# A change to a kernel

A Trainium2 kernel in raw Bass. Each change is traced through the code before it is run; then its result is given, and at the end why.

## The inputs

The reference program's inputs, by name, type and shape:

~~~text
x: float32 [16, 128, 256]
ctx_1024: float32 [16, 128, 256]
g_xattn: float32 [1]
g_ffn: float32 [1]
L0_xattn_ln_g: float32 [256]
L0_xattn_ln_b: float32 [256]
L0_xattn_cln_g: float32 [256]
L0_xattn_cln_b: float32 [256]
L0_xattn_Wq: float32 [256, 1024]
L0_xattn_Wkv: float32 [256, 128]
L0_xattn_Wo: float32 [1024, 256]
L0_xattn_Wff1: float32 [256, 2048]
L0_xattn_Wff2: float32 [1024, 256]
L0_ffn_gate_w: float32 [8, 256]
L0_ffn_up_w: float32 [8, 256, 256]
L0_ffn_up_b: float32 [8, 256]
L0_ffn_down_w: float32 [8, 256, 256]
L0_ffn_down_b: float32 [8, 256]
L0_ffn_sh_up_w: float32 [256, 256]
L0_ffn_sh_up_b: float32 [256]
L0_ffn_sh_down_w: float32 [256, 256]
L0_ffn_sh_down_b: float32 [256]
~~~

## The kernel

This version passes the check below. Parts that the changes do not touch are left out, as marked.

~~~python
from contextlib import ExitStack
import numpy as np
import concourse.bass as bass
from concourse import mybir
F32 = mybir.dt.float32
F32R = mybir.dt.float32r
I32 = mybir.dt.int32
ALU = mybir.AluOpType
ACT = mybir.ActivationFunctionType
AX = mybir.AxisListType
P = 128
NB, D = 16, 256
H, DH = 16, 64
FF = 1024
NE, HID = 8, 256
KT = D // P
NG = NB // 2
GT = 2 * P
NU = 8
NFF = FF // P
EPS = 1e-5
NEWTON = 3
LN_STEPS = 9 + 3 * NEWTON
RSQRT_GUESS = 0x5F3759DF
WO_T = H * DH // P
NEXT = ["K", "V", "QP0", "QP1"]
MIX_PRO = ["TXc", "TXx"] + NEXT
MIX_MID = ["FF0", "QP2", "FF1", "FF2", "QP3", "FF3", "FF4", "X1T", "FF5", "GL", "TXc", "FF6", "FF7",
           "TXx"] + NEXT
MIX_FIRST = [n for n in MIX_MID if n not in ("X1T", "GL")]
MIX_LAST = [n for n in MIX_MID if n not in ["TXc", "TXx"] + NEXT] + ["RK"]
def mix_index(name, g, first, last):
    if g is None:
        return MIX_PRO.index(name)
    if first:
        return len(MIX_PRO) + MIX_FIRST.index(name)
    base = len(MIX_PRO) + len(MIX_FIRST) - len(MIX_MID)
    return g * len(MIX_MID) + (base + (MIX_LAST if last else MIX_MID).index(name))
def ln_base(call):
    return call * LN_STEPS
def mix_bank(name, g, first, last):
    if g is None or first:
        return mix_index(name, g, first, last) % 3
    return (len(MIX_PRO) + len(MIX_FIRST) + (MIX_LAST if last else MIX_MID).index(name)) % 3
CHUNKS_A = ["wkv", "wq0", "wq1", "ff1_0", "ff2_0", "wo_0", "ff1_1", "ff1_2", "ff2_1", "wo_1", "ff1_3"]
EARLY = 6
CHUNK_SLOT = {0: [6], 1: [7], 2: [8], 3: [9], 4: [10]}
LO_ON_POOL = (2, 4, 5, 6, 7, 8, 9, 10)
NSTAGE = 4
NCA = len(CHUNKS_A)
NPOS = NE + 1
STEPS = 4
ST = 4 * P
TPS = ST // P
TILES = 2 * NB + NE - 1
WINDOW = 4
NWIN = (TILES + 1) // WINDOW
SHIFT = 3
assert (TILES - 3) % WINDOW == 0
NTOK = NB * P
REGION = NTOK + P
PAD_ROW = NE * REGION
NPAD = NE - 1
IDLE_ROW = PAD_ROW + NPAD * P
ROW = D + 2 * NE
AHEAD = 2 * GT + P
NTAB = 44
ROUTE_STEPS = 10
USE_X1T, USE_GL = 0, 1
USE_DOWN = [2, 4, 6, 8]
NUSE = 10
RING = 8
def program(nc, x, ctx_in, g_xattn, g_ffn, ln_g, ln_b, cln_g, cln_b, Wq, Wkv, Wo, Wff1, Wff2,
            gate_w, up_w, up_b, down_w, down_b, sh_up_w, sh_up_b, sh_down_w, sh_down_b, out):
    stack = ExitStack()
    with stack:
        def sb(name, shape, dt=F32):
            return stack.enter_context(nc.sbuf_tensor(name, shape, dt))
        def sem(name):
            return stack.enter_context(nc.semaphore(name))
# ... lines 81 to 92 left out
        ones, before = gate_t[:, 4 * NE:4 * NE + P], gate_t[:, 4 * NE + P:4 * NE + 2 * P]
# ... lines 94 to 97 left out
        NROW = 4 + NE + 1 + NE
# ... lines 99 to 103 left out
        norm_probs = sb("norm_probs", [P, 2, 1024])
# ... lines 105 to 137 left out
        def route(width, dt=F32):
            at = next(place_at)
            for _ in range(width // 2 - 1):
                next(place_at)
            t = routing[:, at:at + width]
            return t if dt == F32 else t.bitcast(dt)
# ... lines 144 to 160 left out
        def pairs(rows, k):
            return rows[:, :, D:ROW].rearrange("p t (e k) -> p t e k", k=2)[:, :, :, k:k + 1].rearrange(
                "p t e k -> p t (e k)")
# ... lines 164 to 193 left out
        slot_rows = nc.dram_tensor("slot_rows", (IDLE_ROW + 4 * P, ROW), F32).ap()
        bias_rows = nc.dram_tensor("bias_rows", (2, 2 * NE + 1, D), F32).ap()
        out_rows = out.rearrange("b p d -> (b p) d")
        bank = [stack.enter_context(nc.psum_tensor(f"bank{i}", [P, 512], F32)) for i in range(8)]
# ... lines 198 to 208 left out
        ring_hi_done = sem("ring_hi_done")
        ring_ready = sem("ring_ready")
# ... lines 211 to 279 left out
        y_copied = sem("y_copied")
# ... lines 281 to 289 left out
        def buffer(n):
            if n < NCA:
                i = n % NSTAGE
                return (stage[:, i, :] if i < 2 else spare[:, 0:1024] if i == 2 else slow_stage), i
            i = (0, 1, 3, 0, 1, 3, 2, 0, 1)[n - NCA]
            return (stage[:, i, :] if i < 2 else pr.rearrange("p s h n -> p (s h n)") if i == 2
                    else slow_stage), i
        def tile_loop(eng, step):
            for t in range(-2, WINDOW + 2):
                step(t, t % 4, None)
            with eng.Fori(1, (TILES - 3) // WINDOW - 1) as i:
                for j in range(WINDOW):
                    step(i * WINDOW + (2 + j), (2 + j) % 4, (i, j))
            for t in range(TILES - 1 - WINDOW, TILES + 2):
                step(t, t % 4, None)
        def runs(t):
            return not isinstance(t, int) or 0 <= t < TILES
        def chunk_split(n):
            c, (src, _) = CHUNKS_A[n], buffer(n)
            i = int(c[-1])
            if c.startswith("wq"):
                return src, wq[0][:, i, :], wq[1][:, i, :]
            if c.startswith("ff1"):
                w = [t.rearrange("p k (h n) -> p (k h) n", h=2)[:, :, 256 * i:256 * i + 256] for t in wf1]
                return src.rearrange("p (k n) -> p k n", k=4), w[0], w[1]
            w = [t[:, 4 * i:4 * i + 4, :] for t in (wf2 if c.startswith("ff2") else wo)]
            return src.rearrange("p (k n) -> p k n", k=4), w[0], w[1]
        def expert_split(c):
            dst = shared if c == 0 else experts[:, (c - 1) * 2048:c * 2048].rearrange("p (m k n) -> p m k n", m=4, k=KT)
            return buffer(NCA + c)[0].rearrange("p (m k n) -> p m k n", m=2, k=KT), dst
        def chunk_loads(n):
            s, _ = buffer(n)
            if n >= NCA:
                c = n - NCA
                s = s.rearrange("p (m k n) -> p m k n", m=2, k=KT)
                pair = (sh_up_w, sh_down_w) if c == 0 else (up_w[c - 1], down_w[c - 1])
# ... lines 326 to 332 left out
            if name.startswith("ff1"):
                src = Wff1.rearrange("(k p) (h n) -> p k h n", p=P, h=2)[:, :, :, 256 * i:256 * i + 256]
                dst = s.rearrange("p (k h n) -> p k h n", k=KT, h=2)
                return [(dst[:, k], src[:, k]) for k in range(KT)]
            w = Wff2 if name.startswith("ff2") else Wo
            return [(s.rearrange("p (k n) -> p k n", k=4), w.rearrange("(k p) n -> p k n", p=P)[:, 4 * i:4 * i + 4, :])]
        def stage_value(n):
            return 16 * sum(len(chunk_loads(m)) for m in range(n + 1) if buffer(m)[1] == buffer(n)[1])
        def landed(eng, n):
            eng.wait_ge(stage_full[buffer(n)[1]], stage_value(n))
        def split(eng, n):
            eng.wait_ge(chunk_split_done[n] if n < NCA else ring_ready, 1 if n < NCA else n - NCA + 1)
        def halves(bank_ap, two):
            return bank_ap[:, :].rearrange("p (a n) -> p a n", a=two)
        @block.sync
        def _(sp):
            def load_x(g):
                sp.dma_start(xs[:, 2 * g:2 * g + 2, :], x[2 * g:2 * g + 2].rearrange("b p d -> p b d")
                             ).then_inc(x_in[g], 16)
            def load_ctx(g):
                if g > 0:
                    sp.wait_ge(cnorm_done, g)
                sp.dma_start(ct[:, :, :], ctx_in[2 * g:2 * g + 2].rearrange("b p d -> p b d")
                             ).then_inc(ctx_loaded, 16)
            def load_chunk(n):
                buf = buffer(n)[1]
                before = [m for m in range(n) if buffer(m)[1] == buf]
                if before:
                    split(sp, before[-1])
                for dst, src in chunk_loads(n):
                    sp.dma_start(dst, src).then_inc(stage_full[buf], 16)
            load_ctx(0)
            load_x(0)
            for n in range(NCA):
                load_chunk(n)
                if n == EARLY - 1:
# ... lines 369 to 378 left out
            for c in range(3):
                load_chunk(NCA + c)
            for g in range(3, NG):
                load_ctx(g)
# ... lines 383 to 397 left out
            for c in range(3, 6):
                load_chunk(NCA + c)
            sp.wait_ge(pT_filled, NG * NU)
            load_chunk(NCA + 6)
            load_chunk(NCA + 7)
            sp.wait_ge(wo_done, NG * NU)
            for a in range(2):
                sp.dma_start(brow[a:a + 1, :].bitcast(F32),
                             bias_rows[a, 0:2 * NE].rearrange("(o r) d -> o (r d)", o=1)).then_inc(brow_in, 16)
            load_chunk(NCA + 8)
            def store_tiles(j):
                sp.wait_ge(dn_freed, USE_DOWN[j] + 2)
                sp.dma_start(out[2 + TPS * j:2 + TPS * j + TPS].rearrange("b p d -> p b d"), xs[:, TPS * j:TPS * j + TPS, :]
                             ).then_inc(written, 16)
            def load_tile(t, slot_of):
                packed = sp.value_load(tile_row[0:1, bass.ds(t, 1)], min_val=0, max_val=(IDLE_ROW // P) * 16 - 1)
                unit = sp.snap(packed >> 4)
                sp.dma_start(rows_g[:, slot_of, :], by_tile[bass.ds(unit, 1), :, 0:D].rearrange("a p n -> p (a n)")
                             ).then_inc(gathered[slot_of], 16)
                sp.dma_start(meta[:, bass.ds(t, 1), :].rearrange("p a n -> p (a n)"),
                             pairs_by_tile[bass.ds(unit, 1), :, bass.ds(packed & (NE - 1), 1), :].rearrange("a p e k -> p (a e k)")
                             ).then_inc(gathered[slot_of], 16)
# ... lines 420 to 437 left out
        def _(pool):
# ... lines 439 to 442 left out
            pool.dma_start(dbrow[0:1, :], sh_down_b.rearrange("(a n) -> a n", a=1)).then_inc(dbrow_in, 16)
            pool.dma_start(dbrow[1:NPOS, :], down_b).then_inc(dbrow_in, 16)
            pool.memset(ones.bitcast(F32), 1.0)
            pool.memset(chosen.bitcast(F32), 0.0)
# ... lines 447 to 456 left out
            def split_lo(n):
                src, hi, lo = chunk_split(n)
                pool.wait_ge(chunk_hi_done, n)
                pool.tensor_tensor(lo, src, hi.bitcast(F32), ALU.subtract).then_inc(chunk_split_done[n], 1)
            def transposed_lo(dst, count, ready):
                pool.wait_ge(tfh_done, count)
                pool.tensor_tensor(dst[1][:, :, :], tf[:, :, :], dst[0][:, :, :].bitcast(F32), ALU.subtract
                                   ).then_inc(ready, 1)
            def expert_lo(c):
                src, dst = expert_split(c)
                pool.wait_ge(ring_hi_done, c + 1)
                for m in range(2):
                    done = pool.tensor_tensor(dst[:, 2 * m + 1], src[:, m], dst[:, 2 * m].bitcast(F32), ALU.subtract)
                done.then_inc(ring_ready, 1)
            def send(rows, k):
                pool.indirect_dma_start(slot_rows[:, :], bass.IndirectOffsetOnAxis(ap=slot[:, k:k + 1], axis=0),
                                        rows[:, k // 2, :], None).then_inc(routed, 16)
            def iteration(g, first=False, last=False):
                for s in range(NU):
# ... lines 476 to 481 left out
                    pool.tensor_tensor(uT[1][:, s % 2, :], uf[:, :], uT[0][:, s % 2, :].bitcast(F32),
                                       ALU.subtract).then_inc(u_ready, 1)
                    if s == 0 and not first:
                        pool.wait_ge(slots_done, g)
# ... lines 486 to 513 left out
                    if s == 6 and last:
                        expert_lo(0)
                    if s == 7 and last:
                        expert_lo(1)
                    if first:
                        for n in CHUNK_SLOT.get(s, []):
                            split_lo(n)
                if not last:
                    transposed_lo(xnT, g * 2 + 4, xnT_ready)
                if first:
                    pool.memset(xrow[:, :, D:ROW], 0.0).then_inc(token_done, 1)
                    pool.wait_ge(token_done, 1)
                    pool.iota(tokens, [[P, 2], [0, NE]], base=0, channel_multiplier=1).then_inc(token_done, 1)
            split_lo(2)
            split_lo(4)
            split_lo(5)
            iteration(0, first=True)
            with pool.Fori(1, NG - 1) as g:
                iteration(g)
            iteration(NG - 1, last=True)
            expert_lo(2)
            expert_lo(3)
            pool.wait_ge(pads_stored, 16 * (NE + 1 + NPAD))
            pool.wait_ge(slots_done, NG)
            pool.wait_ge(row_copied, NG)
            pool.wait_ge(token_done, NG + 1)
            for k in range(4):
                send(xrow, k)
            for i in range(4):
                r = slice(32 * i, 32 * i + 32)
                pool.dma_start(out[0, r, :], pad_row[r, 0:D]).then_inc(y_added[i], 16)
            pool.wait_ge(slots_done, NG + 1)
            for k in range(4):
                send(xrow_last, k)
            pool.wait_ge(written, 16 * TPS)
            for t in range(TILES):
                pool.wait_ge(y_copied, t + 1)
                if t >= 1:
                    due = pool.value_load(turn[0:1, t:t + 1], min_val=0, max_val=16)
                if t >= 3:
                    pool.wait_ge(y_added[(t - 3) % 4], 16 * ((t - 3) // 4) + 32)
                if t >= 2:
                    pool.wait_ge(y_added[(t - 2) % 4], due + (16 * ((t - 2) // 4) + 16))
                if t >= 1:
                    pool.wait_ge(y_added[(t - 1) % 4], due + (16 * ((t - 1) // 4) + 16))
                else:
                    for i in range(4):
                        pool.wait_ge(y_added[i], 16)
                pool.sem_inc(send_steps, 1)
                at = (t % RING) * D
                pool.indirect_dma_start(out_rows, bass.IndirectOffsetOnAxis(ap=meta[:, t, 0:1].bitcast(I32), axis=0),
                                        ys[:, at:at + D], None, compute_op=ALU.add).then_inc(y_added[t % 4], 16)
            for i in range(4):
                pool.wait_ge(y_added[i], 16 * len(range(i, TILES, 4)) + 16)
        @block.scalar
        def _(act):
            for i, v in enumerate((ln_g, ln_b, cln_g, cln_b, sh_up_b)):
                act.dma_start(rows[i:i + 1, :], v.rearrange("(a n) -> a n", a=1)).then_inc(rows_in, 16)
            act.dma_start(rows[5:5 + NE, :], up_b).then_inc(rows_in, 16)
            act.dma_start(rows[5 + NE:NROW, :], gate_w).then_inc(rows_in, 16)
            for i, v in enumerate((g_xattn, g_ffn)):
                act.dma_start(gates_in[:, i:i + 1], v.rearrange("(a n) -> a n", a=1).broadcast_to((P, 1))
                              ).then_inc(gates_loaded, 16)
            def transposed_hi(name, g, first, last, dst):
                act.wait_ge(mix_freed, mix_index(name, g, first, last) + 1)
                act.activation(dst[:, :, :], tf[:, :, :], ACT.Copy).then_inc(tfh_done, 1)
            def keys_values_hi(g, first, last):
                b = mix_ps[mix_bank("K", g, first, last)]
# ... lines 582 to 592 left out
            def queries_hi(pair, g, first, last):
                b = mix_ps[mix_bank(f"QP{pair}", g, first, last)]
                act.wait_ge(mix_filled, mix_index(f"QP{pair}", g, first, last) + 1)
                act.activation(q[0][:, 2 * pair:2 * pair + 2, :], halves(b, 2), ACT.Copy).then_inc(qh_done, 1)
            def attended_hi(u, very_first):
                act.wait_ge(pv_filled, u + 1)
                if not very_first:
                    act.wait_ge(wo_done, u)
                v = pv_ps[:, :].rearrange("p (m a n) -> p m a n", m=2, a=2)
                for a in range(2):
                    r = slice(DH * a, DH * a + DH)
                    done = act.activation(oT[0][r, :, :], v[r, :, a, :], ACT.Copy)
                done.then_inc(oh_done, 1)
            def probs_hi(u, very_first):
                act.wait_ge(pT_filled, u + 1)
                if not very_first:
                    act.wait_ge(pv_filled, u)
                act.activation(pT[0][:, :], t_ps[:, :], ACT.Copy).then_inc(pTh_done, 1)
# ... lines 611 to 664 left out
            def x1_hi(g, b):
                act.activation(xmT[0][:, :, bass.ds(g * GT, GT)], halves(b, KT), ACT.Copy).then_inc(xmh_done, 1)
            def second_exp(g):
                act.wait_ge(gap_done, g + 1)
                act.activation(second, gap, ACT.Exp).then_inc(gexp_done, 1)
            def expert_hi(c):
                src, dst = expert_split(c)
                landed(act, NCA + c)
                act.activation(dst[:, 0::2], src, ACT.Copy).then_inc(ring_hi_done, 1)
            def split_hi(n):
                src, hi, _ = chunk_split(n)
                landed(act, n)
                act.activation(hi, src, ACT.Copy).then_inc(chunk_hi_done, 1)
            split_hi(1)
            split_hi(2)
# ... lines 680 to 694 left out
            def hidden_hi(step):
                for m in range(KT):
                    act.wait_ge(up_filled, step * KT + m + 1)
                    if step > 0:
                        act.wait_ge(h_ready, step * KT + m - KT + 1)
                    act.activation(hf[:, m, :], up_ps[2 * (step % 2) + m][:, :], ACT.Silu, bias=cols[:, m, 4:5]
                                   ).then_inc(silu_done, 1)
                    act.wait_ge(silu_done, step * KT + m + 1)
                    if m == 0 and step >= 2:
                        act.wait_ge(dn_filled, USE_DOWN[step - 2] + 2)
                    act.activation(hh[:, step % 2, 0, m, :], hf[:, m, :], ACT.Copy).then_inc(hh_done, 1)
# ... lines 706 to 722 left out
            def tile_step(t, c, loop):
                if runs(t):
                    act.wait_ge(tile_up_filled, t + 1)
                    if not (isinstance(t, int) and t < 2):
                        act.wait_ge(hT_filled, t - 1)
                    act.activation(hs[:, c % 2, :], bank[2 + c % 2][:, 0:HID], ACT.Silu).then_inc(tile_silu_done, 1)
                if runs(t + 2):
                    act.wait_ge(gT_filled, t + 3)
                    act.activation(xg[0][:, c % 2], halves(bank[c % 2], 4)[:, 0:2, :], ACT.Copy).then_inc(xgh_done, 1)
                if runs(t - 1):
                    act.wait_ge(hT_filled, t)
                    if not (isinstance(t, int) and t < 3):
                        act.wait_ge(tile_down_filled, t - 2)
                    act.activation(hsT[0][(c + 1) % 2][:, :, :], halves(bank[4 + (c + 1) % 2], 4)[:, 0:2, :], ACT.Copy
                                   ).then_inc(hTh_done, 1)
            tile_loop(act, tile_step)
        @block.vector
        def _(dve):
            def norm_step(call, k, lo, hi, g_ctx, g_x, g_x1, after):
# ... lines 742 to 747 left out
                if k < 3:
# ... lines 749 to 754 left out
                    else:
                        done = dve.memset(rt[:, c], 0.0)
                elif k == 3:
                    dve.tensor_tensor(mean[:, c], bn[:, c, 1], bn[:, c, 4], ALU.add)
                    dve.tensor_tensor(rt[:, c], bn[:, c, 1], bn[:, c, 4], ALU.subtract)
                    done = dve.tensor_tensor(var[:, c], bn[:, c, 2], bn[:, c, 5], ALU.add)
                elif k == 4:
                    done = dve.tensor_tensor(rt[:, c], rt[:, c], rt[:, c], ALU.mult)
                elif k == 5:
                    done = dve.scalar_tensor_tensor(var[:, c], rt[:, c], D / 4.0, var[:, c], ALU.mult, ALU.add)
                elif k == 6:
                    dve.tensor_scalar(mean[:, c], mean[:, c], 0.5, None, ALU.mult)
                    for at, a, b in ((slice(0, 2), 1.0, EPS), (slice(2, 4), 1.0 + EPS, EPS * EPS), (slice(4, 6), 1.0, EPS)):
                        if lo <= at.start < hi:
                            done = dve.tensor_scalar(var[:, at], var[:, at], a / D, b, ALU.mult, ALU.add)
                elif k == 7:
                    done = dve.tensor_scalar(rt[:, c].bitcast(I32), var[:, c].bitcast(I32), 1, None,
                                             ALU.logical_shift_right)
                elif k == 8:
                    done = dve.tensor_scalar(ry[:, c].bitcast(I32), rt[:, c].bitcast(I32), -1.0, float(RSQRT_GUESS),
                                             ALU.mult, ALU.add)
                elif k % 3 == 0:
                    done = dve.tensor_tensor(rt[:, c], ry[:, c], ry[:, c], ALU.mult)
                elif k % 3 == 1:
                    done = dve.scalar_tensor_tensor(rt[:, c], rt[:, c], -0.5, var[:, c], ALU.mult, ALU.mult)
                else:
                    done = dve.scalar_tensor_tensor(ry[:, c], rt[:, c], 1.5, ry[:, c], ALU.add, ALU.mult)
                done.then_inc(ln_step, 1)
            def norm_apply(call, tiles, dst, col, done):
                dve.wait_ge(ln_step, ln_base(call) + LN_STEPS)
                for i, t in enumerate(tiles):
                    last = dve.tensor_scalar(dst[:, i, :], t, mean[:, col + i:col + i + 1], ry[:, col + i:col + i + 1],
                                             ALU.subtract, ALU.mult)
                last.then_inc(done, 1)
            def x_tiles(g):
                return [xs[:, bass.ds(g * 2 + i, 1), :].rearrange("p a n -> p (a n)") for i in range(2)]
# ... lines 791 to 822 left out
            def queries_lo(pair, g, first, last, gn):
                b = mix_ps[mix_bank(f"QP{pair}", g, first, last)]
                dve.wait_ge(qh_done, gn * 4 + (pair + 1))
                dve.tensor_tensor(q[1][:, 2 * pair:2 * pair + 2, :], halves(b, 2),
                                  q[0][:, 2 * pair:2 * pair + 2, :].bitcast(F32), ALU.subtract).then_inc(mix_freed, 1)
            def early_lo(n):
                src, hi, lo = chunk_split(n)
                dve.wait_ge(chunk_hi_done, n)
                dve.tensor_tensor(lo, src, hi.bitcast(F32), ALU.subtract).then_inc(chunk_split_done[n], 1)
            for t in kz:
                last = dve.memset(t[:].bitcast(F32), 0.0)
# ... lines 834 to 855 left out
            for i, (name, dst, ready) in enumerate((("TXc", cnT, cnT_ready), ("TXx", xnT, xnT_ready))):
                transposed(name, None, False, False, 0)
                dve.wait_ge(tfh_done, i + 1)
                dve.tensor_tensor(dst[1], tf[:, :, :], dst[0].bitcast(F32), ALU.subtract).then_inc(ready, 1)
            early_lo(1)
            keys_values_lo(None, False, False, 0)
# ... lines 862 to 866 left out
            dve.wait_ge(gw_done, 1)
            dve.tensor_tensor(gw_t[:, 1], gate_cols, gw_t[:, 0].bitcast(F32), ALU.subtract).then_inc(gw_done, 1)
            dve.wait_ge(dbrow_in, 32)
            place = [t[:, 0, (NB - 2) * P:NB * P] for t in xmT]
# ... lines 871 to 877 left out
            def attended_lo(u):
                dve.wait_ge(oh_done, u + 1)
                v = pv_ps[:, :].rearrange("p (m a n) -> p m a n", m=2, a=2)
                for a in range(2):
                    r = slice(DH * a, DH * a + DH)
                    done = dve.tensor_tensor(oT[1][r, :, :], v[r, :, a, :], oT[0][r, :, :].bitcast(F32), ALU.subtract)
                done.then_inc(o_ready, 1)
            def x1_lo(g, b):
                at = bass.ds(g * GT, GT)
                dve.wait_ge(xmh_done, g + 1)
                return dve.tensor_tensor(xmT[1][:, :, at], halves(b, KT), xmT[0][:, :, at].bitcast(F32), ALU.subtract)
            def iteration(g, first=False, last=False):
                call = g + 1
                lo, hi = 4 if last else 0, 4 if first else 6
                at_step = 0
                def small_step():
                    nonlocal at_step
                    if at_step < LN_STEPS:
                        norm_step(call, at_step, lo, hi, None if last else g + 1, None if last else g + 1,
                                  None if first else g - 1, (xnorm_done, g + 1))
                    at_step += 1
                for s in range(NU + 2):
# ... lines 900 to 944 left out
                    if 1 <= s <= NU:
                        dve.wait_ge(pTh_done, u)
                        dve.tensor_tensor(pT[1][:, :], t_ps[:, :], pT[0][:, :].bitcast(F32), ALU.subtract
                                          ).then_inc(pT_ready, 1)
                    if s > 0:
# ... lines 950 to 1016 left out
            def take_logits(n, b):
                dve.wait_ge(lt_filled, n + 1)
                return dve.tensor_copy(lgt, b[:, GT:GT + 2 * NE].rearrange("p (t e) -> p t e", t=2))
            def best_logits(n):
                for t in range(2):
                    done = dve.max(top[:, t, :], lgt[:, t, :])
                done.then_inc(route_step, 1)
            def best_experts(n):
                dve.wait_ge(route_step, n * ROUTE_STEPS + 1)
                dve.tensor_tensor(gap, top[:, :, 1], top[:, :, 0], ALU.subtract).then_inc(gap_done, 1)
                for t in range(2):
                    done = dve.max_index(top_at[:, t, :], top[:, t, :], lgt[:, t, :])
                done.then_inc(route_step, 1)
            def expert_numbers(n):
                dve.wait_ge(route_step, n * ROUTE_STEPS + 2)
                dve.tensor_copy(top_e, top_at[:, :, 0:2]).then_inc(route_step, 1)
            def hot_choices(n):
                dve.wait_ge(route_step, n * ROUTE_STEPS + 3)
                dve.tensor_tensor(hot, top_e.unsqueeze(3).broadcast_to((P, 2, 2, NE)),
                                  iota_e.unsqueeze(1).unsqueeze(1).broadcast_to((P, 2, 2, NE)), ALU.is_equal
                                  ).then_inc(route_step, 1)
            def choose(n):
                dve.wait_ge(route_step, n * ROUTE_STEPS + 4)
                dve.tensor_tensor(chosen[:, 0:2 * NE].rearrange("p (t e) -> p t e", t=2), hot[:, :, 0, :], hot[:, :, 1, :],
                                  ALU.add).then_inc(chosen_done, 1)
            def choice_total(n):
                dve.wait_ge(gexp_done, n + 1)
                dve.tensor_scalar(total, second, 1.0, 1e-20, ALU.add, ALU.add).then_inc(route_step, 1)
            def choice_inverse(n):
                dve.wait_ge(route_step, n * ROUTE_STEPS + 5)
                dve.reciprocal(inverse, total).then_inc(route_step, 1)
            def choice_weights(n):
                dve.wait_ge(route_step, n * ROUTE_STEPS + 6)
                dve.tensor_scalar(weight[:, :, 0], inverse, gates[:, 1:2], None, ALU.mult)
                dve.scalar_tensor_tensor(weight[:, :, 1], second, gates[:, 1:2], inverse, ALU.mult, ALU.mult
                                         ).then_inc(route_step, 1)
            def weight_parts(n):
                dve.wait_ge(route_step, n * ROUTE_STEPS + 7)
                dve.tensor_tensor(weight8, weight.unsqueeze(3).broadcast_to((P, 2, 2, NE)), hot, ALU.mult
                                  ).then_inc(route_step, 1)
            def weight_sums(n, rows):
                dve.wait_ge(route_step, n * ROUTE_STEPS + 8)
                dve.tensor_tensor(pairs(rows, 1), weight8[:, :, 0, :], weight8[:, :, 1, :], ALU.add)
            def token_ranks(b):
                dve.tensor_tensor(rank, b[:, 0:2 * NE].rearrange("p (t e) -> p t e", t=2),
                                  taken.unsqueeze(1).broadcast_to((P, 2, NE)), ALU.add)
                return dve.tensor_copy(added, b[:, 2 * NE:3 * NE])
            def slot_parts(n):
                dve.tensor_tensor(taken, taken, added, ALU.add)
                dve.tensor_tensor(slots8, rank.unsqueeze(2).broadcast_to((P, 2, 2, NE)), hot, ALU.mult
                                  ).then_inc(route_step, 1)
            def slot_sums(n):
                dve.wait_ge(route_step, n * ROUTE_STEPS + 9)
                dve.tensor_reduce(slot_f, slots8, AX.X, ALU.add).then_inc(route_step, 1)
            def slot_numbers(n):
                dve.wait_ge(route_step, n * ROUTE_STEPS + 10)
                dve.tensor_copy(slot, slot_f.rearrange("p t c -> p (t c)")).then_inc(slots_done, 1)
            def residual(g):
                dve.wait_ge(wo_done, g * NU + NU)
                at = xs[:, bass.ds(g * 2, 2), :]
                dve.scalar_tensor_tensor(at, halves(out_ps, 2), gates[:, 0:1], at, ALU.mult, ALU.add
                                         ).then_inc(x1_done, 1)
# ... lines 1079 to 1086 left out
            def hidden_lo(step):
                for m in range(KT):
                    dve.wait_ge(hh_done, step * KT + m + 1)
                    dve.tensor_tensor(hh[:, step % 2, 1, m, :], hf[:, m, :], hh[:, step % 2, 0, m, :].bitcast(F32),
                                      ALU.subtract).then_inc(h_ready, 1)
            def add_shared(j):
                for pair in range(2):
                    use = USE_DOWN[j] + pair
                    at = xs[:, TPS * j + 2 * pair:TPS * j + 2 * pair + 2, :]
                    dve.wait_ge(dn_filled, use + 1)
                    dve.wait_ge(dn_freed, use)
                    dve.scalar_tensor_tensor(at, halves(dn_ps[use % 4], 2), gates[:, 1:2], at, ALU.mult, ALU.add
                                             ).then_inc(dn_freed, 1)
            links = 0
            def link(ins):
                nonlocal links
                links += 1
                ins.then_inc(table_step, 1)
                dve.wait_ge(table_step, links)
            def tables():
                link(dve.tensor_scalar(count_i.bitcast(I32), taken[0:1, :], P - 1.0, None, ALU.add))
                link(dve.tensor_scalar(count_t.bitcast(I32), count_i.bitcast(I32), 7, None, ALU.logical_shift_right))
                link(dve.scalar_tensor_tensor(ntiles, iota_e[0:1, :], -float(REGION // P), count_t.bitcast(I32),
                                              ALU.mult, ALU.add))
                link(dve.tensor_tensor(upto_n, upto, ntiles.unsqueeze(1).broadcast_to((1, NE, NE)), ALU.mult))
                link(dve.tensor_reduce(ends, upto_n, AX.X, ALU.add))
                ends_t = ends.unsqueeze(1).broadcast_to((1, NTAB, NE))
                link(dve.tensor_tensor(tile_cmp, iota_tile.unsqueeze(2).broadcast_to((1, NTAB, NE)), ends_t, ALU.is_ge))
                link(dve.tensor_reduce(tile_e, tile_cmp, AX.X, ALU.add))
                link(dve.tensor_tensor(tile_cmp, tile_cmp, ends_t, ALU.mult))
                link(dve.scalar_tensor_tensor(tile_unit, tile_e, float(REGION // P), iota_tile, ALU.mult, ALU.add))
                link(dve.tensor_reduce(tile_start, tile_cmp, AX.X, ALU.max))
                dve.tensor_scalar(tile_m, tile_e, NE - 1.0, None, ALU.min)
                link(dve.tensor_tensor(tile_unit, tile_unit, tile_start, ALU.subtract))
                dve.scalar_tensor_tensor(tile_row[:, 0:40], tile_unit[:, 0:40], 16.0, tile_m[:, 0:40], ALU.mult, ALU.add
                                         ).then_inc(tables_done, 1)
            def turn_table():
                n = TILES - 1
                link(dve.tensor_tensor(tile_new[:, 0:n], tile_e[:, 1:TILES], tile_e[:, 0:n], ALU.not_equal))
                link(dve.scalar_tensor_tensor(tile_new[:, 0:n], tile_e[:, 1:TILES], float(NE), tile_new[:, 0:n],
                                              ALU.is_lt, ALU.mult))
                dve.tensor_scalar(turn[:, 1:TILES], tile_new[:, 0:n], 16.0, None, ALU.mult)
                by_window = tile_m.rearrange("p (w k) -> p w k", k=WINDOW)
                link(dve.tensor_copy(pack, by_window[:, 0:NWIN, 0]))
                for k in range(1, WINDOW + 2):
                    link(dve.scalar_tensor_tensor(pack, by_window[:, k // WINDOW:k // WINDOW + NWIN, k % WINDOW],
                                                  float(1 << (SHIFT * k)), pack, ALU.mult, ALU.add))
                dve.tensor_copy(window, pack).then_inc(tables_done, 1)
            def expert_lo(c):
                src, dst = expert_split(c)
                dve.wait_ge(ring_hi_done, c + 1)
                dve.wait_ge(ring_ready, c)
                dve.tensor_tensor(dst[:, 1::2], src, dst[:, 0::2].bitcast(F32), ALU.subtract).then_inc(ring_ready, 1)
            g = NG - 1
            residual(g)
            dve.wait_ge(x1_done, NG)
            for k in range(LN_STEPS):
                norm_step(NG + 1, k, 4, 6, None, None, g, (x1norm_done, g))
            norm_apply(NG + 1, x_tiles(g), xrow_last[:, :, 0:D], 4, x1norm_done)
            hidden_lo(0)
            dve.wait_ge(dn_filled, USE_X1T + 1)
            x1_lo(g, dn_ps[USE_X1T % 4]).then_inc(dn_freed, 1)
            expert_lo(4)
            gl = dn_ps[USE_GL % 4]
            dve.wait_ge(dn_filled, USE_GL + 1)
            dve.tensor_copy(lgT_last, gl[0:NE, 0:GT]).then_inc(lgt_done, 1)
            hidden_lo(1)
            link(take_logits(g, gl))
            best_logits(g)
            best_experts(g)
            expert_numbers(g)
            hot_choices(g)
            choose(g)
            choice_total(g)
            choice_inverse(g)
            choice_weights(g)
            weight_parts(g)
            weight_sums(g, xrow_last)
            dve.wait_ge(ranks_filled, NG)
            token_ranks(gl[:, GT + 2 * NE:]).then_inc(dn_freed, 1)
            dve.wait_ge(dn_freed, USE_GL + 1)
            slot_parts(g)
            slot_sums(g)
            dve.wait_ge(routed, 64 * NG)
            slot_numbers(g)
            add_shared(0)
            expert_lo(5)
            hidden_lo(2)
            dve.wait_ge(pad_done, 3)
            dve.wait_ge(pads_stored, 16 * (NE + 1 + NPAD))
            tables()
            add_shared(1)
            turn_table()
            expert_lo(6)
            hidden_lo(3)
            expert_lo(7)
            add_shared(2)
            expert_lo(8)
            add_shared(3)
            def tile_step(t, c, loop):
                if runs(t + 2):
                    dve.wait_ge(xgh_done, t + 3)
                    dve.tensor_tensor(xg[1][:, c % 2], halves(bank[c % 2], 4)[:, 0:2, :], xg[0][:, c % 2].bitcast(F32),
                                      ALU.subtract).then_inc(xg_ready, 1)
                if runs(t - 1):
                    dve.wait_ge(hTh_done, t)
                    dve.tensor_tensor(hsT[1][(c + 1) % 2][:, :, :], halves(bank[4 + (c + 1) % 2], 4)[:, 0:2, :],
                                      hsT[0][(c + 1) % 2][:, :, :].bitcast(F32), ALU.subtract).then_inc(hT_ready, 1)
                if runs(t - 2):
                    dve.wait_ge(tile_down_filled, t - 1)
                    b = (c + 2) % 4
                    if isinstance(t, int):
                        n, weight = t - 2, meta[:, t - 2, 1:2]
                        y_at = slice((n % RING) * D, (n % RING) * D + D)
                        if n >= RING:
                            dve.wait_ge(y_added[n % 4], 16 * (n // 4))
                        elif n == RING // 2:
                            dve.wait_ge(ring_ready, NPOS)
                    else:
                        i, j = loop
                        weight = meta[:, bass.ds(i * WINDOW + j, 1), 1:2].rearrange("p a n -> p (a n)")
                        y_at = bass.ds(dve.snap((i & 1) * (WINDOW * D) + j * D), D)
                        dve.wait_ge(y_added[j], i * 16)
                    dve.tensor_scalar(ys[:, y_at], bank[6 + c % 2][:, 0:D], weight, None, ALU.mult).then_inc(y_copied, 1)
            tile_loop(dve, tile_step)
        @block.tensor
        def _(pe):
            def matmul3(ps, wts, mov, first, last):
                pe.matmul(ps, wts[1], mov[0], start=first, stop=False, skip_group_check=True)
                pe.matmul(ps, wts[0], mov[0], start=False, stop=False, skip_group_check=True)
                return pe.matmul(ps, wts[0], mov[1], start=False, stop=last, skip_group_check=True)
            def mix(name, g, first, last):
                n = mix_index(name, g, first, last)
                if not (isinstance(n, int) and n < 3):
                    pe.wait_ge(mix_freed, n - 2)
                return mix_ps[mix_bank(name, g, first, last)]
            def transposes(b, tiles):
                for i in range(2):
                    for k in range(KT):
                        done = pe.transpose(b[:, k * GT + i * P:k * GT + (i + 1) * P], tiles[:, i, k * P:(k + 1) * P],
                                            ident[:, :])
                return done
            def norm_T(name, g, first, last, gn):
                b = mix(name, g, first, last)
                isx = name == "TXx"
                pe.wait_ge(xnorm_done if isx else cnorm_done, gn + 1)
                transposes(b, xn[:, 0:2] if isx else xn[:, 2:4]).then_inc(mix_filled, 1)
            def keys(g, first, last, gn):
                b = mix("K", g, first, last)
                if g is not None and not first:
                    count_choices(b[:, GT:], g - 1).then_inc(ranks_filled, 1)
                pe.wait_ge(cnT_ready, gn + 1)
                for k in range(KT):
                    done = matmul3(b[:, 0:GT], [w[:, k, :] for w in wkk], [t[:, k, :] for t in cnT], k == 0, k == KT - 1)
                done.then_inc(mix_filled, 1)
            def values(g, first, last, gn):
                b = mix("V", g, first, last)
                for i in range(2):
                    for k in range(KT):
                        done = matmul3(b[:, i * GT:(i + 1) * GT], [t[:, k, i * P:(i + 1) * P] for t in cnT],
                                       [w[:, k, :].unsqueeze(1).broadcast_to((P, 2, P)) for w in wv],
                                       k == 0, k == KT - 1)
                done.then_inc(mix_filled, 1)
            def queries(pair, g, first, last, gn):
                b = mix(f"QP{pair}", g, first, last)
                pe.wait_ge(xnT_ready, gn + 1)
                for i in range(2):
                    m = 2 * pair + i
                    for k in range(KT):
                        done = matmul3(b[:, i * GT:(i + 1) * GT], [w[:, k, m * P:(m + 1) * P] for w in wq],
                                       [t[:, k, :] for t in xnT], k == 0, k == KT - 1)
                done.then_inc(mix_filled, 1)
            def logits(b, g):
                for k in range(KT):
                    done = matmul3(b[:, 0:GT], [w[k] for w in gw],
                                   [t[:, k, bass.ds(g * GT, GT)] for t in xmT], k == 0, k == KT - 1)
                return done
            def turn_logits(b, src):
                for t in range(2):
                    done = pe.transpose(b[:, GT + t * NE:GT + (t + 1) * NE], src[:, t * P:(t + 1) * P], ident[0:NE, 0:NE])
                done.then_inc(lt_filled, 1)
            def count_choices(b, n):
                pe.wait_ge(chosen_done, n + 1)
                pe.matmul(b[:, 0:3 * NE], before, chosen, start=True, stop=False, skip_group_check=True)
                pe.matmul(b[:, NE:3 * NE], ones, chosen[:, 0:2 * NE], start=False, stop=False, skip_group_check=True)
                return pe.matmul(b[:, 2 * NE:3 * NE], ones, chosen[:, 0:NE], start=False, stop=True,
                                 skip_group_check=True)
            def attend(u, s, very_first):
                pe.wait_ge(pT_ready, u + 1)
                if not very_first:
                    pe.wait_ge(o_ready, u)
                matmul3(pv_ps[:, :], [t[:, s % 2, :] for t in vv], [t[:, :] for t in pT], True, True
                        ).then_inc(pv_filled, 1)
            def project(u, s, last_of_group):
                pe.wait_ge(o_ready, u + 1)
                b = s % 2
                for m in range(2):
                    done = matmul3(out_ps[:, b * D:(b + 1) * D], [t[:, m, :] for t in oT],
                                   [w[:, 2 * (s // 2) + m, :] for w in wo], False, last_of_group)
                done.then_inc(wo_done, 1)
            def iteration(g, first=False, last=False):
                def chunk(n):
                    if first:
                        split(pe, n)
                for s in range(NU + 2):
                    u = g * NU + s
# ... lines 1293 to 1382 left out
            norm_T("TXx", None, False, False, 0)
            split(pe, 0)
            keys(None, False, False, 0)
            values(None, False, False, 0)
            split(pe, 1)
            split(pe, 2)
            queries(0, None, False, False, 0)
            queries(1, None, False, False, 0)
# ... lines 1391 to 1394 left out
            def down_bank(use):
                if use >= 4:
                    pe.wait_ge(dn_freed, use - 3)
                return dn_ps[use % 4]
            def add_bias(b, row):
                pe.matmul(b, pick, shared_brow if row is None else brow[:, bass.ds(row, D)], start=True, stop=False,
                          skip_group_check=True)
            def shared_up(j):
                for m in range(KT):
                    if j >= 2:
                        pe.wait_ge(silu_done, (j - 2) * KT + m + 1)
                    for k in range(KT):
                        done = matmul3(up_ps[2 * (j % 2) + m][:, :], [shared[:, a, k, m * P:(m + 1) * P] for a in range(2)],
                                       [t[:, k, j * ST:(j + 1) * ST] for t in xmT], k == 0, k == KT - 1)
                    done.then_inc(up_filled, 1)
            def shared_down(j, halves_of=(0, 1)):
                pe.wait_ge(h_ready, KT * j + KT)
                for pair in halves_of:
                    b = down_bank(USE_DOWN[j] + pair)
                    for i in range(2):
                        t = 2 * pair + i
                        add_bias(b[:, i * D:(i + 1) * D], None)
                        for k in range(KT):
                            done = matmul3(b[:, i * D:(i + 1) * D], [hh[:, j % 2, a, k, t * P:(t + 1) * P] for a in range(2)],
                                           [shared[:, 2 + a, k, 0:D] for a in range(2)], False, k == KT - 1)
                    done.then_inc(dn_filled, 1)
            def expert_w(e):
                def w(m, k, at, n):
                    return experts[:, bass.ds(e * 2048 + ((m * KT + k) * HID + at), n)]
                return w
            split(pe, NCA)
            pe.wait_ge(exp_done, NG * NU)
            shared_up(0)
            project(NG * NU - 1, NU - 1, True)
            pe.wait_ge(pT_ready, NG * NU)
            shared_up(1)
            shared_up(2)
            pe.wait_ge(mix_freed, len(MIX_PRO) + len(MIX_FIRST) + (NG - 2) * len(MIX_MID) + len(MIX_LAST))
            pe.wait_ge(x1norm_done, NG)
            transposes(down_bank(USE_X1T), xrow_last).then_inc(dn_filled, 1)
            gl = down_bank(USE_GL)
            pe.wait_ge(dn_freed, USE_X1T + 1)
            logits(gl, NG - 1).then_inc(dn_filled, 1)
            pe.wait_ge(shared_brow_in, 32)
            shared_down(0, (0,))
            pe.wait_ge(lgt_done, NG)
            turn_logits(gl, lgT_last)
            shared_down(0, (1,))
            count_choices(gl[:, GT + 2 * NE:], NG - 1).then_inc(ranks_filled, 1)
            shared_down(1)
            shared_up(3)
            shared_down(2)
            shared_down(3)
            experts_of = None
            def tile_step(t, c, loop):
                nonlocal experts_of
                k = loop[1] if loop else t - 2 if t < 2 else (t - 2) % WINDOW
                if loop is None and t == 0:
                    for n in range(NE):
                        split(pe, NCA + 1 + n)
                    pe.wait_ge(brow_in, 32)
                    pe.wait_ge(tables_done, 2)
                    pe.wait_ge(silu_done, KT * TPS)
                if loop is None and t == -2:
                    pe.wait_ge(silu_done, KT * (TPS - 1))
                if loop is None and t == 1:
                    pe.wait_ge(dn_freed, NUSE)
                if t == 0 if loop is None and t < WINDOW else k == 0:
                    w = loop[0] if loop else max(t - 2, 0) // WINDOW
                    experts_of = pe.value_load(window[0:1, bass.ds(w, 1)])
                if runs(t):
                    e = pe.snap((experts_of >> (SHIFT * (k + 2))) & (NE - 1))
                    b = bank[2 + c % 2][:, 0:HID]
                    pe.wait_ge(xg_ready, t + 1)
                    add_bias(b, e * D)
                    for kt in range(KT):
                        done = matmul3(b, [x[:, c % 2, kt, :] for x in xg], [expert_w(e)(a, kt, 0, HID) for a in range(2)],
                                       False, kt == KT - 1)
                    done.then_inc(tile_up_filled, 1)
                if runs(t + 2):
                    g = (c + 2) % 4
                    pe.wait_ge(gathered[g], loop[0] * 32 + 64 if loop else 32 * ((t + 2) // 4 + 1))
                    b = bank[c % 2]
                    for kt in range(KT):
                        done = pe.transpose(b[:, kt * P:(kt + 1) * P], rows_g[:, g, kt * P:(kt + 1) * P], ident[:, :])
                    done.then_inc(gT_filled, 1)
                if runs(t - 1):
                    pe.wait_ge(tile_silu_done, t)
                    b = bank[4 + (c + 1) % 2]
                    for kt in range(KT):
                        done = pe.transpose(b[:, kt * P:(kt + 1) * P], hs[:, (c + 1) % 2, kt * P:(kt + 1) * P], ident[:, :])
                    done.then_inc(hT_filled, 1)
                if runs(t - 2):
                    e = pe.snap((experts_of >> (SHIFT * k)) & (NE - 1))
                    b = bank[6 + c % 2][:, 0:D]
                    pe.wait_ge(hT_ready, t - 1)
                    if not (isinstance(t, int) and t < 4):
                        pe.wait_ge(y_copied, t - 3)
                    add_bias(b, e * D + NE * D)
                    for kt in range(KT):
                        done = matmul3(b, [x[c % 2][:, kt, :] for x in hsT],
                                       [expert_w(e)(2 + a, kt, 0, D) for a in range(2)], False, kt == KT - 1)
                    done.then_inc(tile_down_filled, 1)
            tile_loop(pe, tile_step)
_INS = ["x", "ctx_1024", "g_xattn", "g_ffn", "L0_xattn_ln_g", "L0_xattn_ln_b", "L0_xattn_cln_g", "L0_xattn_cln_b",
# ... lines 1500 to 1502 left out
def kernel(**inputs):
# ... lines 1504 to 1507 left out
    for name in _INS:
        a = np.ascontiguousarray(inputs[name])
        arrays[f"in_{name}"] = a
        args.append(nc.dram_tensor(f"in_{name}", a.shape, mybir.dt.from_np(a.dtype), kind="ExternalInput").ap())
    args.append(nc.dram_tensor("out_x", (4 + NB, P, D), F32, kind="ExternalOutput").ap())
# ... lines 1513 to 1516 left out
~~~

## The check

Each version is built for the chip and then run in the instruction-level simulator with its race detector on. The run must end, and the outputs must be finite and agree with the reference within bounds. A version can fail by a data race, a semaphore race, a deadlock, NaN or inf, wrong values, a read of memory that it has not written, or a refusal by the build. The simulator fills memory that was never written with NaN and refuses most reads of bytes that still belong to an earlier tile.

## Change 1, to the kernel above

~~~diff
--- before.py
+++ after.py
@@ -545,6 +545,8 @@
             pool.wait_ge(slots_done, NG + 1)
             for k in range(4):
                 send(xrow_last, k)
+            for c in range(4, NPOS):
+                expert_lo(c)
             pool.wait_ge(written, 16 * TPS)
             for t in range(TILES):
                 pool.wait_ge(y_copied, t + 1)
@@ -1132,11 +1134,6 @@
                     link(dve.scalar_tensor_tensor(pack, by_window[:, k // WINDOW:k // WINDOW + NWIN, k % WINDOW],
                                                   float(1 << (SHIFT * k)), pack, ALU.mult, ALU.add))
                 dve.tensor_copy(window, pack).then_inc(tables_done, 1)
-            def expert_lo(c):
-                src, dst = expert_split(c)
-                dve.wait_ge(ring_hi_done, c + 1)
-                dve.wait_ge(ring_ready, c)
-                dve.tensor_tensor(dst[:, 1::2], src, dst[:, 0::2].bitcast(F32), ALU.subtract).then_inc(ring_ready, 1)
             g = NG - 1
             residual(g)
             dve.wait_ge(x1_done, NG)
@@ -1146,7 +1143,6 @@
             hidden_lo(0)
             dve.wait_ge(dn_filled, USE_X1T + 1)
             x1_lo(g, dn_ps[USE_X1T % 4]).then_inc(dn_freed, 1)
-            expert_lo(4)
             gl = dn_ps[USE_GL % 4]
             dve.wait_ge(dn_filled, USE_GL + 1)
             dve.tensor_copy(lgT_last, gl[0:NE, 0:GT]).then_inc(lgt_done, 1)
@@ -1170,18 +1166,14 @@
             dve.wait_ge(routed, 64 * NG)
             slot_numbers(g)
             add_shared(0)
-            expert_lo(5)
             hidden_lo(2)
             dve.wait_ge(pad_done, 3)
             dve.wait_ge(pads_stored, 16 * (NE + 1 + NPAD))
             tables()
             add_shared(1)
             turn_table()
-            expert_lo(6)
             hidden_lo(3)
-            expert_lo(7)
             add_shared(2)
-            expert_lo(8)
             add_shared(3)
             def tile_step(t, c, loop):
                 if runs(t + 2):
@@ -1450,8 +1442,6 @@
                 nonlocal experts_of
                 k = loop[1] if loop else t - 2 if t < 2 else (t - 2) % WINDOW
                 if loop is None and t == 0:
-                    for n in range(NE):
-                        split(pe, NCA + 1 + n)
                     pe.wait_ge(brow_in, 32)
                     pe.wait_ge(tables_done, 2)
                     pe.wait_ge(silu_done, KT * TPS)
@@ -1464,6 +1454,7 @@
                     experts_of = pe.value_load(window[0:1, bass.ds(w, 1)])
                 if runs(t):
                     e = pe.snap((experts_of >> (SHIFT * (k + 2))) & (NE - 1))
+                    pe.wait_ge(ring_ready, e + 2)
                     b = bank[2 + c % 2][:, 0:HID]
                     pe.wait_ge(xg_ready, t + 1)
                     add_bias(b, e * D)
~~~

### Trace

1. The diff, in order.
- Pool gains `for c in range(4, NPOS): expert_lo(c)`, c = 4..8, after the `xrow_last` sends and before the `written` wait. It touches the stage buffers, `experts`, `ring_hi_done` and `ring_ready`.
- Vector loses its own `expert_lo`, with its waits on `ring_hi_done` and `ring_ready`.
- Vector loses the calls for c = 4, 5, 6, 7 and 8, at five places before the tile loop.
- TensorE loses the t = 0 loop `split(pe, NCA + 1 + n)`, which waited `ring_ready` up to 9.
- TensorE gains `pe.wait_ge(ring_ready, e + 2)` in each tile's up stage.

2. Are the increments of `ring_ready` still right? Pool's `expert_lo(c)` subtracts for m = 0 and m = 1 and puts one increment on the m = 1 instruction. Pool calls c = 0, 1 in the last iteration, then 2, 3, then 4..8, so the values run 1..9. The Trainium skill says that an instruction completes when all eight cores have drained their writes, and that each core takes instructions in its own order. The m = 1 completion therefore covers m = 0 on every core. With Vector's calls gone, Pool is the only printed incrementer, so the old `dve.wait_ge(ring_ready, c)` handover is no longer needed.

3. Are the operands legal on Pool? `src` is `buffer(NCA + c)[0]` viewed (m 2, k 2, n 256); `dst` for c ≥ 1 is a 2048-wide slice viewed (m 4, k 2, n 256). Each subtraction is [P, 2, 256] in SBUF on both sides, with no PSUM. For c = 4, slots 1 and 3 of `experts[:, 6144:8192]` receive lo, the same set as Vector's `dst[:, 1::2]`. c = 1..3 already use this path.

4. Does the new wait name the right count? Expert e is chunk c = e + 1, whose split brings `ring_ready` to c + 1 = e + 2. For e = 0 that is 2, for e = 3 it is 5, for e = 7 it is 9.
- t = 0: k = -2, shift 0, entry 0 of window 0. t = 1: k = -1, entry 1.
- t = 2: k = 0, w = 0, entry 2. A loop trip with i = 1, j = 0 is t = 6, w = 1, entry 2, which is tile 6.
- t = 38, the last tile: k = 0, w = 9, entry 2, again tile 38.
`pack` holds entries 0..5 and `tile_m` is clamped to 7, so e stays within 0..7. At t = 0 the `tables_done` wait still precedes the `window` load. A register in a wait has a printed precedent: `due + (...)` on Pool.

5. Does the down stage read `experts` unguarded? For tile t - 2 it uses `experts_of >> (SHIFT * k)`, the same tile's number whose up stage ran earlier on TensorE with the wait. `ring_ready` only rises, so the earlier wait covers slots 2 and 3 of that expert as well. Hi is covered because each lo follows `ring_hi_done` ≥ c + 1.

6. Can the move deadlock? Pool now reaches c = 4 after `slots_done` ≥ NG + 1 = 9. Buffer indices for c = 0..8 are 0, 1, 3, 0, 1, 3, 2, 0, 1. Loads of 5 and 7 need splits 2 and 3, both before Pool's sends. Load 8 needs split 4, thus `slots_done` 9.
- Vector reaches `slot_numbers(g)` after `hidden_lo(0)`, `hidden_lo(1)` and the routing chain, with ScalarE's `second_exp`; no printed step there needs c ≥ 4.
- TensorE up to `shared_down(3)` needs only `split(pe, NCA)`, which is c = 0.
- SP blocks at load 8 after `brow`; `store_tiles` and the tile loads come later.
- Pool's `written` wait comes after its splits, so the stores it needs can follow load 8.
The place of `expert_hi(8)` on ScalarE lies in lines left out. A cycle would need it ahead of `second_exp` or `hidden_hi(1)`; no printed line shows that.

7. Does a stage buffer get refilled too soon? SP's `load_chunk` waits for the preceding user by `split(sp, before[-1])`: load 8 waits `ring_ready` ≥ 5, which Pool's read of chunk 4 from buffer 1 sets. Load 7 waits ≥ 4 for chunk 3. These lines keep their meaning with Pool as the reader.

8. Do tile-phase writes land on buffers that Pool still reads? This is the sharpest question, since TensorE no longer holds tile 0 until 9 splits are done. With tile 0 on expert 0, TensorE's new wait holds Vector's write of `ys` entry 0 only to `ring_ready` = 2. `ys` has RING * D = 2048 columns; its declaration is left out. Vector keeps `elif n == RING // 2: dve.wait_ge(ring_ready, NPOS)`, so entries 4..7, columns 1024..2047, are written only after all nine splits. `norm_probs` is [P, 2, 1024], and `pr` flattens to 1024 columns, used as the buffer of chunk 6. A `ys` over `norm_probs`, with `pr` as the second half, would fit that wait exactly, but the aliasing itself is not printed. The first half has no such wait printed; no printed line places it on a stage buffer.

9. Other tile buffers: `xg[0]` is written by ScalarE from t = -2, which even before the change was not held behind the last split. `xg[1]` was behind Vector's own program order, and `hs` and `hsT` behind the removed TensorE wait. Their declarations are left out, and nothing printed puts them on stage memory.

10. Are lo writes into `experts` early against older contents? Pool's c ≥ 4 follows `slots_done` 9, which Vector signals after `wo_done` of the last unit and `x1norm_done`. That is later than Vector's old c = 4. For c = 6..8 the move can be earlier than Vector's old place, but each lo follows the ScalarE hi write into the same expert block.

11. Neighbours of the removed calls: after `x1_lo` comes `wait_ge(dn_filled, USE_GL + 1)`, then a copy from another bank. After `slot_numbers`, `add_shared(0)` touches `xs`. After `turn_table`, `hidden_lo(3)` touches `hf` and `hh` behind `hh_done`. `add_shared(2)` and `add_shared(3)` use different `xs` ranges, with `dn_freed` waits. No producer and consumer are brought together. Vector's later ordering on Pool's splits comes from the `NPOS` wait.

12. Weighing: counts, shapes, expert numbers and the load chain all close. The riskiest new access is Vector's `ys` write while Pool may still read chunk 6; the `ring_ready` ≥ `NPOS` wait at n = 4 closes it for the second half. What remains is aliasing in unprinted declarations and ScalarE's unprinted order, giving a possible race or hang but no shown one. The forecast is that the version passes.

Verdict before the run: it passes the check (chance of passing: 79 in 100).

### Result

The version failed with a data race.

~~~text
RaceCondition: Single-core race (core 0)
WRITE(norm_probs) without proper synchronization with prior op READ(norm_probs) which is Pool instruction #243, but this WRITE is only synchronized with Pool instructions through #240.
Prior Instruction I-926 :  PL TensorTensor wait:S[ring_hi_done]>=7 out=[dt.float32r@weights_set+12800:[[20480, 128], [1, 512]]] in=[dt.float32@norm_probs_set+1024:[[2048, 128], [1, 512]], dt.float32@weights_set+12288:[[20480, 128], [1, 512]]] op=AluOpType.subtract 
Current Instruction I-3700 : DVE TensorScalarPtr out=[dt.float32@norm_probs_set:R[DVE_tmp_3698][[2048, 128], [1, 256]]] in=[dt.float32@bank6_set:[[512, 128], [1, 256]], dt.float32@th_set:R[DVE_tmp_3707][[256, 128], [1, 1]]] op0=AluOpType.mult reverse0=False op1=AluOpType.bypass reverse1=False apply_transpose=False is_tensor_scalar_addr=False is_scalar_tensor_tensor=False is_tensor_tensor_scan=False negate_second_output=False  update:S[y_copied]++1
~~~

## Trying a fix

The prior operation is Pool's first subtraction of `expert_lo(6)` (`ring_hi_done` >= 7), reading `norm_probs` from column 1024. The current one is Vector's register-addressed `ys` write: loop trip i = 1, j = 0 is t = 6, n = 4, columns 1024..1279. It is ordered only behind Pool #240; two instructions per chunk make that chunk 4. The guard `elif n == RING // 2` never emits a wait: unrolled steps give n up to 3, then n from 32 (TILES = 39), while n = 4 goes through the `else` branch, which waits only for `y_added[j]`. Removing Vector's `expert_lo` calls and TensorE's nine-split wait exposed this. A repair must order that write behind `ring_ready` 9. The last unrolled step before the loop, n = 3, does so and keeps earlier tiles free.

~~~diff
--- before.py
+++ after.py
@@ -1193,5 +1193,5 @@
                         if n >= RING:
                             dve.wait_ge(y_added[n % 4], 16 * (n // 4))
-                        elif n == RING // 2:
+                        elif n == RING // 2 - 1:
                             dve.wait_ge(ring_ready, NPOS)
                     else:
~~~

At t = 5 Vector now really waits for `ring_ready` 9, so every loop write to the upper `ys` half follows Pool's read of chunk 6. Pool's nine splits precede its `written` wait and tile loop, and load 8 precedes SP's tile loads, so no printed cycle arises. Left-out ScalarE placement and aliasing of `hs` or `hsT` remain risks, though tiles 0 to 3 apparently reached the detector without a report. Likely a pass. Chance of passing: 85 in 100.

The patched version passed the check.

The run confirms that `ring_ready` 9, waited for at t = 5, orders the loop's `ys` writes behind Pool's reads; the patched version was not run on a chip. It cures the fault and keeps the work on Pool. "keeps earlier tiles free" holds for tiles 0 to 2: tile 3's `ys` write waits as well. Chunk 6 alone needs 7. The remarks on ScalarE's placement and on aliasing guessed at left-out lines.

## Why change 1 failed

The rule, from the Trainium skill, is that unsynchronised engines touching one memory are a real hazard: a chip could subtract from overwritten weights (not run). Before the change Vector read chunk 6 itself, ahead of its tile loop, and its own `dve.wait_ge(ring_ready, c)` in the removed calls for c = 7 and 8 protected the `ys` writes, as did TensorE's wait for all nine splits ahead of tile 0, which Vector follows through `tile_down_filled`, although the guard was never emitted.

The trace in hindsight. Step 8 went wrong. It found the right pair, then closed it with `elif n == RING // 2: dve.wait_ge(ring_ready, NPOS)` and said that entries 4..7 "are written only after all nine splits". It assumed that the line is reached, though step 4 had already placed i = 1, j = 0 at t = 6, which passes a non-integer t.

Step 11 repeated the error with "Vector's later ordering on Pool's splits comes from the `NPOS` wait", and step 12 rested the pass on it. Step 2 was right that no handover wait is needed for the count, but the removed Vector calls also gave Vector its order against the read of chunk 6. The possible hang of step 6 did not appear in the patched version, which leaves that load chain unchanged.

To carry over. When work moves from one engine to another and a remaining wait must take over its ordering, check with the loop's real bounds that the wait is emitted, especially where a tile loop has Python-integer ends and a register-driven middle.
